# A change to a kernel

A Trainium2 kernel in raw Bass. Each change is traced through the code before it is run; then its result is given, and at the end why.

## The inputs

The reference program's inputs, by name, type and shape:

~~~text
x: float32 [2, 1024, 256]
ctx_1024: float32 [2, 64, 256]
mask_BxSxS2_ik1: int32 [2, 1024, 64]
L0_xattn_Wq: float32 [256, 256]
L0_xattn_bq: float32 [256]
L0_xattn_Wk: float32 [256, 256]
L0_xattn_bk: float32 [256]
L0_xattn_Wv: float32 [256, 256]
L0_xattn_bv: float32 [256]
L0_xattn_Wo: float32 [256, 256]
L0_xattn_bo: float32 [256]
L0_ffn_P_w: float32 [64, 256]
L0_ffn_U1: float32 [12, 64]
L0_ffn_U2: float32 [12, 64]
L0_ffn_U3: float32 [12, 64]
L0_ffn_W1: float32 [12, 256, 256]
L0_ffn_W2: float32 [12, 256, 256]
L0_ffn_b2: float32 [12, 256]
~~~

## The kernel

This version passes the check below. Parts that the changes do not touch are left out, as marked.

~~~python
from contextlib import ExitStack
import concourse.bass as bass
from concourse import mybir
ALU = mybir.AluOpType
ACT = mybir.ActivationFunctionType
AX_X = mybir.AxisListType.X
F32 = mybir.dt.float32
F32R = mybir.dt.float32r
BF16 = mybir.dt.bfloat16
I32 = mybir.dt.int32
U32 = mybir.dt.uint32
P = 128
MASKED = -2.0 ** 99
# ... lines 14 to 16 left out
def xattn_ffn_kernel(nc: bass.Bass, x, mask, ctx_t, wq_t, bq, wk_t, bk, wv_t, bv, wo_t, bo,
                     p_w, u_t, w1_t, w2_t, b2, out):
    BATCH, SEQ, D = x.shape
    KEYS = mask.shape[2]
    HEADS = 16
    DK = D // HEADS
    C = D // P
    TPB = SEQ // P
    T = BATCH * TPB
    EXPERTS = w1_t.shape[1]
    PAIRS = EXPERTS // 2
    ROUTES = 3 * EXPERTS
    HPC = P // DK
    HP = HEADS // 2
    VW = DK + 1
    CHUNKS = 2 * PAIRS
    RING = 3
    SCALE = float(DK) ** -0.5
    assert 2 * KEYS == P and C == 2 and EXPERTS % 2 == 0 and CHUNKS == T - 4
    def later(t, n):
        return not isinstance(t, int) or t >= n
    def slot1(t):
# ... lines 39 to 46 stand in the diff
    with ExitStack() as ctx:
        def sb(name, shape, dt=F32):
            return ctx.enter_context(nc.sbuf_tensor(name, shape, dt))
        def sem(name):
            return ctx.enter_context(nc.semaphore(name))
        x_all = sb("x_all", [P, T, D])
        mask_all = sb("mask_all", [P, T, KEYS], I32)
        ctx_sb = sb("ctx_sb", [P, C, BATCH * KEYS])
        wk_sb = sb("wk_sb", [P, C, D])
        wq_sb = sb("wq_sb", [P, C, D])
        wv_sb = sb("wv_sb", [P, C, D])
        wo_sb = sb("wo_sb", [P, C, D])
        bq_sb = sb("bq_sb", [P, C])
        bk_sb = sb("bk_sb", [P, C])
        bv_sb = sb("bv_sb", [P, D])
# ... lines 62 to 68 stand in the diff
        head_of = sb("head_of", [P, HPC])
        iota_e = sb("iota_e", [P, EXPERTS])
        minus_half = sb("minus_half", [P, 1])
# ... lines 72 to 74 left out
        ident_b = sb("ident_b", [P, P], BF16)
        mask_bias = sb("mask_bias", [P, T, KEYS], BF16)
        ctx_dup = sb("ctx_dup", [P, C, BATCH, 2, KEYS])
        kt = sb("kt", [P, C, BATCH * KEYS])
        kt_h = sb("kt_h", [P, C, BATCH * KEYS])
        kt_l = sb("kt_l", [P, C, BATCH * KEYS])
        kbd_h = sb("kbd_h", [P, C, BATCH, HPC, KEYS], F32R)
        kbd_l = sb("kbd_l", [P, C, BATCH, HPC, KEYS], F32R)
# ... lines 83 to 90 stand in the diff
        mean_var = sb("mean_var", [P, 2])
        var_eps = sb("var_eps", [P, 1])
        rstd = sb("rstd", [P, 1])
        xn = sb("xn", [P, D])
# ... lines 95 to 97 left out
        s_d = sb("s_d", [P, HEADS, KEYS])
        s_max = sb("s_max", [P, HEADS])
        prob = sb("prob", [P, HEADS, KEYS])
        prob_t = sb("prob_t", [P, HP, P])
        r_sum = sb("r_sum", [P, HEADS])
        a_n = sb("a_n", [P, D])
# ... lines 104 to 109 stand in the diff
        top = sb("top", [P, 3, 8])
        top_i = sb("top_i", [P, 3, 8], U32)
        top_d = sb("top_d", [P, 3, TOP_K])
        top_e = sb("top_e", [P, 3 * TOP_K])
        e_sum = sb("e_sum", [P, 3])
        e_rec = sb("e_rec", [P, 3])
        top_w = sb("top_w", [P, 3, TOP_K])
        at_e = sb("at_e", [P, 3, EXPERTS, TOP_K])
# ... lines 118 to 124 stand in the diff
        h = sb("h", [P, D])
        h_h = sb("h_h", [P, C, P], F32R)
        h_l = sb("h_l", [P, C, P], F32R)
        banks = ctx.enter_context(nc.psum_tensor("banks", [P, 8, 512], F32))
        ps_s = banks[:, 0:2, :].rearrange("p b (h k) -> p (b h) k", k=KEYS)
        ps_pt = banks[:, 2:4, :].rearrange("p b n -> p (b n)").rearrange("p (j t) -> p j t", t=P)
        ps_v = banks[:, 4, 0:HP * 2 * VW]
        ps_x = banks[:, 5, 0:D].rearrange("p (c t) -> p c t", c=C)
        ps_a = banks[:, 6, 0:D].rearrange("p (c t) -> p c t", c=C)
        ps_o = banks[:, 6, 0:D]
        ps_q = banks[:, 7, 0:D].rearrange("p (c t) -> p c t", c=C)
# ... lines 136 to 151 stand in the diff
        xb_ready = sem("xb_ready")
        bn_done, stats_ready, xn_ready = sem("bn_done"), sem("stats_ready"), sem("xn_ready")
        xt_done, xt_copied = sem("xt_done"), sem("xt_copied")
        q_done, q_hi, q_ready = sem("q_done"), sem("q_hi"), sem("q_ready")
        s_done, s_maxed, s_ready = sem("s_done"), sem("s_maxed"), sem("s_ready")
        p_ready, pt_done, pt_copied = sem("p_ready"), sem("pt_done"), sem("pt_copied")
        pv_done, sum_rec, a_ready = sem("pv_done"), sem("sum_rec"), sem("a_ready")
        at_done, a_hi, a_lo = sem("at_done"), sem("a_hi"), sem("a_lo")
        o_done, x2_ready = sem("o_done"), sem("x2_ready")
# ... lines 161 to 168 stand in the diff
        acc = sem("acc")
        h_ready, ht_done, h_hi, h_lo = sem("h_ready"), sem("ht_done"), sem("h_hi"), sem("h_lo")
        stored = sem("stored")
        x_dram = x.rearrange("b (p j) d -> b p j d", j=TPB)
        out_dram = out.rearrange("b (p j) d -> p b j d", j=TPB)
        mask_dram = mask.rearrange("b (p j) k -> b p j k", j=TPB)
        rows = lambda w: w.rearrange("(c p) n -> p c n", c=C)
        w_dram = [w.rearrange("(c p) e o -> p c (e o)", c=C) for w in (w1_t, w2_t)]
# ... lines 177 to 198 stand in the diff
                    sp.wait_ge(w_split, n - RING + 1)
                sp.dma_start(stage[:, n % RING, :, :],
                             w_dram[layer][:, :, pair * 2 * D:(pair + 1) * 2 * D]).then_inc(w_in[n % RING], 16)
            def store(b, j, sums):
                sp.wait_ge(acc, sums)
                sp.dma_start(out_dram[:, b, j, :], x_all[:, j + b * TPB, :]).then_inc(stored, 16)
            for b in range(BATCH):
                with sp.Fori(0, TPB if b < BATCH - 1 else TPB - 1) as j:
                    store(b, j, 2 * SUMS * j + (2 * SUMS * b * TPB + 3 * SUMS))
            store(BATCH - 1, TPB - 1, 2 * SUMS * T)
            sp.wait_ge(stored, 16 * T)
        @block.gpsimd
        def _(pool):
            pool.memset(ident[:, :], 0.0).then_inc(consts_set, 1)
            pool.memset(ones[:, :], 1.0).then_inc(consts_set, 1)
            pool.memset(head_of[:, :], 1.0).then_inc(consts_set, 1)
            pool.memset(minus_half[:, :], -0.5).then_inc(consts_set, 1)
            pool.memset(eps[:, :], LN_EPS).then_inc(consts_set, 1)
            pool.memset(euler[:, :], EULER).then_inc(consts_set, 1)
            pool.iota(iota_e[:, :], pattern=[[1, EXPERTS]], base=0, channel_multiplier=0,
                      allow_small_or_imprecise_dtypes=True).then_inc(consts_set, 1)
            pool.wait_ge(consts_set, 7)
            pool.affine_select(out=ident[:, :], in_=ident[:, :], compare_op=ALU.not_equal, fill=1.0, base=0,
                               pattern=[[-1, P]], channel_multiplier=1).then_inc(consts_set, 1)
            pool.affine_select(out=head_of[:, :], in_=head_of[:, :], compare_op=ALU.is_ge, fill=0.0, base=0,
                               pattern=[[-DK, HPC]], channel_multiplier=1).then_inc(consts_set, 1)
# ... lines 225 to 230 stand in the diff
                pool.wait_ge(var, t + 1)
                pool.tensor_tensor(rstd[:, :], var_eps[:, :], minus_half[:, :], ALU.pow).then_inc(out_sem, 1)
            def add_output_bias(t):
                pool.wait_ge(xn_ready, t + 1)
                pool.tensor_tensor(x_all[:, t, :], x_all[:, t, :], bo_sb[:, :], ALU.add).then_inc(xb_ready, 1)
            def split_weights(n, slot):
                pool.wait_ge(w_hi, n + 1)
                pool.tensor_tensor(w_l[:, n, :, :], stage[:, slot, :, :], w_h[:, n, :, :].bitcast(F32),
                                   ALU.subtract).then_inc(w_split, 1)
# ... lines 240 to 249 stand in the diff
                    split_weights(g * RING + r, r)
            for n in range(CHUNKS - RING, CHUNKS):
                if n < CHUNKS - 1:
                    attention(n + 5)
                else:
                    add_output_bias(T - 1)
                    inverse_deviation(0, stats2_ready, var2_ready, rstd2_ready)
                split_weights(n, n % RING)
            def exponentials(t):
# ... lines 259 to 270 stand in the diff
                    act.wait_ge(q_done, t)
                nc.scalar.activation(xn_t[:, :, :], ps_x, ACT.Copy).then_inc(xt_copied, 1)
            def q_high(t):
                act.wait_ge(q_done, t + 1)
                if later(t, 1):
                    act.wait_ge(s_done, t)
                for c in range(C):
                    nc.scalar.activation(q_h[:, c, :], ps_q[:, c, :], ACT.Identity,
                                         bias=bq_sb[:, c:c + 1]).then_inc(q_hi, 1)
            def exp_scores(t):
                act.wait_ge(s_ready, t + 1)
                if later(t, 1):
                    act.wait_ge(pt_done, 2 * t)
                nc.scalar.activation(prob[:, :, :], s_d[:, :, :], ACT.Exp).then_inc(p_ready, 1)
            def copy_pt(t):
                if later(t, 1):
                    act.wait_ge(pv_done, t)
                for half in range(2):
                    act.wait_ge(pt_done, 2 * t + half + 1)
                    j = half * HP // 2
                    nc.scalar.activation(prob_t[:, j:j + HP // 2, :], ps_pt[:, j:j + HP // 2, :],
                                         ACT.Copy).then_inc(pt_copied, 1)
            def a_high(t):
                act.wait_ge(at_done, t + 1)
# ... lines 295 to 310 stand in the diff
            copy_xt(3)
            def attention(t):
                copy_pt(t)
                a_high(t - 1)
                q_high(t + 2)
                exp_scores(t + 1)
            def split_weights(g, r):
                act.wait_ge(w_in[r], g * 16 + 16)
                nc.scalar.activation(w_h[:, g * RING + r, :, :], stage[:, r, :, :], ACT.Copy).then_inc(w_hi, 1)
            attention(1)
            copy_xt(4)
            with act.Fori(0, CHUNKS // RING - 1) as g:
                for r in range(RING):
                    attention(g * RING + (r + 2))
                    split_weights(g, r)
                    copy_xt(g * RING + (r + 5))
            for r in range(RING):
                attention(T - 2 - RING + r)
# ... lines 329 to 342 stand in the diff
            def copy_c3t(t):
                act.wait_ge(c3t_done, t + 1)
                nc.scalar.activation(c3_t[:, :], ps_c3, ACT.Copy).then_inc(c3t_copied, 1)
            def gelu(t, acc_count):
                act.wait_ge(acc, acc_count)
                if later(t, 1):
                    act.wait_ge(ht_done, t)
                nc.scalar.activation(h[:, :], h_in[:, :], ACT.Gelu).then_inc(h_ready, 1)
            gelu(0, SUMS)
            def experts(t):
# ... lines 353 to 359 stand in the diff
            h_high(T - 2)
            copy_c3t(T - 2)
            gelu(T - 1, SUMS * 2 * (T - 1))
# ... lines 363 to 365 left out
        def _(dve):
            def statistics(t, src, done, ready):
                dve.bn_stats(bn[:, :], src[:, t, :]).then_inc(done, 1)
# ... lines 369 to 371 left out
            def normalise(t, src, dst, rstd_sem, ready):
                dve.wait_ge(rstd_sem, t + 1)
                dve.tensor_scalar(dst[:, :], src[:, t, :], mean_var[:, 0:1], rstd[:, 0:1],
                                  ALU.subtract, ALU.mult).then_inc(ready, 1)
            def stats1(t):
                statistics(t, x_all, bn_done, stats_ready)
            def normalise1(t):
                if later(t, 1):
                    dve.wait_ge(xt_done, t)
                normalise(t, x_all, xn, rstd_ready, xn_ready)
# ... lines 382 to 384 left out
            def q_low(t):
# ... lines 386 to 388 left out
                for c in range(C):
                    ins = dve.scalar_tensor_tensor(out=q_l[:, c, :], in0=ps_q[:, c, :], scalar=bq_sb[:, c:c + 1],
                                                   in1=q_h[:, c, :].bitcast(F32), op0=ALU.add, op1=ALU.subtract)
                ins.then_inc(q_ready, 1)
# ... lines 393 to 395 left out
            def subtract_max(t):
# ... lines 397 to 399 left out
                dve.tensor_tensor(s_d[:, :, :], ps_s, s_max[:, :].unsqueeze(2).to_broadcast([P, HEADS, KEYS]),
                                  ALU.subtract).then_inc(s_ready, 1)
            def divide_by_sum(t):
                dve.wait_ge(pv_done, t + 1)
                pv = ps_v.rearrange("p (h v) -> p h v", v=VW)
                dve.reciprocal(r_sum[:, :], pv[:, :, DK]).then_inc(sum_rec, 1)
                dve.wait_ge(sum_rec, t + 1)
                if later(t, 1):
                    dve.wait_ge(at_done, t)
                dve.tensor_tensor(a_n[:, :].rearrange("p (h v) -> p h v", v=DK), pv[:, :, 0:DK],
                                  r_sum[:, :].unsqueeze(2).to_broadcast([P, HEADS, DK]),
                                  ALU.mult).then_inc(a_ready, 1)
            def a_low(t):
                dve.wait_ge(a_hi, t + 1)
                if later(t, 1):
                    dve.wait_ge(o_done, t)
                dve.tensor_tensor(a_l[:, :, :], ps_a, a_h[:, :, :].bitcast(F32), ALU.subtract).then_inc(a_lo, 1)
            def add_attention(t):
                dve.wait_ge(o_done, t + 1)
                dve.wait_ge(xb_ready, t + 1)
                o = ps_o_last if isinstance(t, int) and t == T - 1 else ps_o
                dve.tensor_tensor(x_all[:, t, :], o, x_all[:, t, :], ALU.add).then_inc(x2_ready, 1)
            dve.wait_ge(x_in[0], 16)
# ... lines 423 to 429 stand in the diff
            dve.wait_ge(kt_done, 1)
            for c in range(C):
                dve.tensor_scalar(kt[:, c, :], banks[:, 0, c * P:(c + 1) * P], bk_sb[:, c:c + 1], SCALE,
                                  ALU.add, ALU.mult).then_inc(setup_dve, 1)
            dve.wait_ge(setup_dve, 3)
# ... lines 435 to 458 stand in the diff
                for side in range(2):
                    r = slice(side * KEYS, (side + 1) * KEYS)
                    v = banks[r, 2 + b, 0:D].rearrange("p (j s v) -> p j s v", s=2, v=DK)[:, :, side, :]
# ... lines 462 to 468 stand in the diff
            normalise1(2)
            stats1(3)
            max_scores(1)
# ... lines 472 to 490 stand in the diff
                subtract_max(t + 1)
                a_low(t - 1)
                q_low(t + 2)
                normalise1(t + 3)
                divide_by_sum(t)
# ... lines 496 to 509 stand in the diff
            def find_top(t):
                n = ROUTE_STEPS * t
                dve.wait_ge(z_done, t + 1)
                dve.tensor_copy(z_sb[:, :, :].rearrange("p r e -> p (r e)"), ps_z).then_inc(route, 1)
# ... lines 514 to 518 left out
                if later(t, 1):
                    dve.wait_ge(e_ready, t)
                dve.tensor_tensor(top_d[:, :, :], top[:, :, 0:TOP_K],
                                  top[:, :, 0:1].to_broadcast([P, 3, TOP_K]), ALU.subtract).then_inc(route, 1)
                for r in range(3):
                    dve.max_index(top_i[:, r, :], top[:, r, :], z_sb[:, r, :]).then_inc(route, 1)
            def combine_weights(t):
                n = ROUTE_STEPS * t + ROUTE_INDEX
                dve.wait_ge(route, n)
                dve.tensor_tensor(at_e[:, :, :, :],
                                  top_i[:, :, 0:TOP_K].unsqueeze(2).to_broadcast([P, 3, EXPERTS, TOP_K]),
                                  iota_e[:, :].unsqueeze(1).unsqueeze(3).to_broadcast([P, 3, EXPERTS, TOP_K]),
                                  ALU.is_equal).then_inc(route, 1)
# ... lines 532 to 537 left out
                dve.tensor_tensor(top_w[:, :, :], e, e_rec[:, :].unsqueeze(2).to_broadcast([P, 3, TOP_K]),
                                  ALU.mult).then_inc(route, 1)
                dve.wait_ge(route, n + 4)
                dve.tensor_tensor(w_at_e[:, :, :, :], at_e[:, :, :, :],
                                  top_w[:, :, :].unsqueeze(2).to_broadcast([P, 3, EXPERTS, TOP_K]),
                                  ALU.mult).then_inc(route, 1)
                dve.wait_ge(route, n + 5)
                if later(t, 1):
                    dve.wait_ge(c_moved, t)
                dve.tensor_reduce(c_new[:, :, :], w_at_e[:, :, :, :], AX_X, ALU.add).then_inc(route, 1)
            def move_weights(t):
                dve.wait_ge(route, ROUTE_STEPS * (t + 1))
                if later(t, 1):
                    dve.wait_ge(c3t_done, t)
                    dve.wait_ge(acc, SUMS * (2 * t + 1))
                dve.tensor_copy(c_cur[:, :, :], c_new[:, :, :]).then_inc(c_moved, 1)
            def sum_pair(slot, pair, weights, sums, added):
                dve.wait_ge(pair_done, PAIRS * slot + pair + 1)
                for e in (2 * pair, 2 * pair + 1):
                    product = banks[:, BANK[pair], (e % 2) * D:(e % 2 + 1) * D]
                    if pair == 0 and e >= added:
                        dve.tensor_scalar(sums[e % 2][:, :], product, weights[:, e:e + 1], None,
                                          ALU.mult).then_inc(acc, 1)
                        continue
                    if pair > 0:
                        dve.wait_ge(acc, SUMS * slot + e - 1)
                    dve.scalar_tensor_tensor(out=sums[e % 2][:, :], in0=product, scalar=weights[:, e:e + 1],
                                             in1=sums[e % 2][:, :], op0=ALU.mult, op1=ALU.add).then_inc(acc, 1)
# ... lines 566 to 579 stand in the diff
                dve.tensor_tensor(sum2[0][:, :], ps_y, x_all[:, t, :], ALU.add).then_inc(y_added, 1)
                dve.wait_ge(y_added, t + 1)
                dve.wait_ge(c_moved, t + 1)
            def layer2_pairs(t, pairs):
                for pair in pairs:
                    sum_pair(slot2(t), pair, c_cur[:, 1, :], sum2, 1)
                    if pair == PAIRS - 1:
                        last_sum(slot2(t), sum2, x_all[:, t, :])
            max_scores(T - 2)
            subtract_max(T - 2)
            statistics(0, x_all, bn2_done, stats2_ready)
            a_low(T - 4)
            q_low(T - 1)
# ... lines 593 to 602 stand in the diff
            add_attention(T - 3)
            combine_weights(0)
            normalise2(1)
            layer1_pairs(0, range(0, 2))
            a_low(T - 2)
            divide_by_sum(T - 1)
# ... lines 609 to 617 stand in the diff
            def experts(t, ahead=True):
                if ahead:
                    statistics(t + 2, x_all, bn2_done, stats2_ready)
                layer1_pairs(t + 1, range(0, 3))
                if ahead:
                    normalise2(t + 2)
                layer1_pairs(t + 1, range(3, 4))
                h_low(t)
                layer1_pairs(t + 1, range(4, PAIRS))
                start_layer2(t)
                layer2_pairs(t, range(0, 1))
                if ahead:
                    xf_low(t + 2)
# ... lines 631 to 633 left out
                layer2_pairs(t, range(4, PAIRS))
# ... lines 635 to 638 left out
            with dve.Fori(1, T - 2) as t:
# ... lines 640 to 643 left out
            layer2_pairs(T - 1, range(PAIRS))
        @block.tensor
        def _(pe):
            def split_product(dst, left, right):
                (lh, ll), (rh, rl) = left, right
                terms = [(c, a, b) for c in range(C) for a, b in ((lh, rh), (ll, rh), (lh, rl))]
                for i, (c, a, b) in enumerate(terms):
                    ins = pe.matmul(dst, a(c), b(c), start=(i == 0), stop=(i == len(terms) - 1))
                return ins
# ... lines 653 to 659 stand in the diff
                                        ctx_sb[:, c, :], start=(c == 0), stop=(c == C - 1))
                ins.then_inc(kt_done, 1)
            def values_project():
                pe.wait_ge(v_in, 16)
                pe.wait_ge(setup_dve, 1)
                for b in range(BATCH):
                    for c in range(C):
                        ins = pe.matmul(banks[:, 2 + b, 0:D], ctx_dup[:, c, b, :, :].rearrange("p s k -> p (s k)"),
# ... lines 668 to 674 stand in the diff
                ins.then_inc(g_done, 1)
            def transpose_x(t):
                pe.wait_ge(xn_ready, t + 1)
                if later(t, 1):
                    pe.wait_ge(xt_copied, t)
                for c in range(C):
                    ins = pe.transpose(ps_x[:, c, :], xn[:, c * P:(c + 1) * P], ident[:, :])
                ins.then_inc(xt_done, 1)
            def queries(t):
                pe.wait_ge(xt_copied, t + 1)
                if later(t, 1):
                    pe.wait_ge(q_ready, t)
                for m in range(C):
                    for c in range(C):
                        ins = pe.matmul(ps_q[:, m, :], wq_sb[:, c, m * P:(m + 1) * P], xn_t[:, c, :],
                                        start=(c == 0), stop=(c == C - 1))
                ins.then_inc(q_done, 1)
            def scores(t, b):
# ... lines 693 to 695 left out
                for c in range(C):
# ... lines 697 to 702 left out
                    ins = pe.matmul(banks[:, c, :], q_h[:, c, :], kl, start=False, stop=True)
                ins.then_inc(s_done, 1)
            def transpose_probs(t):
# ... lines 706 to 708 left out
                for half in range(2):
                    for j in range(half * HP // 2, (half + 1) * HP // 2):
                        ins = pe.transpose(ps_pt[:, j, :], prob[:, 2 * j:2 * j + 2, :].rearrange("p h k -> p (h k)"),
                                           ident[:, :])
                    ins.then_inc(pt_done, 1)
            def weigh_values(t, b):
                if later(t, 1):
                    pe.wait_ge(a_ready, t)
                for half in range(2):
                    pe.wait_ge(pt_copied, 2 * t + half + 1)
                    for j in range(half * HP // 2, (half + 1) * HP // 2):
                        ins = pe.matmul(ps_v[:, j * 2 * VW:(j + 1) * 2 * VW], prob_t[:, j, :], v_ext[:, b, j, :],
                                        start=True, stop=True)
                ins.then_inc(pv_done, 1)
            def transpose_a(t):
                pe.wait_ge(a_ready, t + 1)
                if later(t, 1):
                    pe.wait_ge(x2_ready, t)
                for c in range(C):
                    ins = pe.transpose(ps_a[:, c, :], a_n[:, c * P:(c + 1) * P], ident[:, :])
                ins.then_inc(at_done, 1)
            def output_project(t):
                pe.wait_ge(a_lo, t + 1)
                o = ps_o_last if isinstance(t, int) and t == T - 1 else ps_o
                split_product(o, (whole(a_h), whole(a_l)), (whole(wo_h), whole(wo_l))).then_inc(o_done, 1)
            def transpose_xf(t):
                pe.wait_ge(xf_ready, t + 1)
# ... lines 736 to 766 stand in the diff
                        pe.wait_ge(acc, SUMS * slot - SUMS + 2 * pair + 2)
                    n = layer * PAIRS + pair
# ... lines 769 to 788 stand in the diff
            transpose_x(3)
            pe.wait_ge(setup_dve, SETUP)
            def attention(t, b, b_next):
                scores(t + 1, b_next)
                transpose_probs(t)
                transpose_a(t - 1)
# ... lines 795 to 802 stand in the diff
            attention(T - 3, BATCH - 1, BATCH - 1)
            transpose_xf(0)
            scores(T - 1, BATCH - 1)
            transpose_probs(T - 2)
            transpose_a(T - 3)
            logits(0)
            weigh_values(T - 2, BATCH - 1)
            output_project(T - 3)
            pe.wait_ge(w_split, PAIRS)
            pe.wait_ge(s_ready, T)
            expert_pairs(0, range(0, 2), xf_parts, 0)
            transpose_probs(T - 1)
            transpose_a(T - 2)
            weigh_values(T - 1, BATCH - 1)
            output_project(T - 2)
            expert_pairs(0, range(2, 4), xf_parts, 0)
            transpose_a(T - 1)
            expert_pairs(0, range(4, 5), xf_parts, 0)
            pe.wait_ge(a_lo, T)
            expert_pairs(0, range(5, PAIRS), xf_parts, 0)
            transpose_xf(1)
            output_project(T - 1)
            logits(1)
            pe.wait_ge(w_split, CHUNKS)
            def experts(t, ahead=True):
                expert_pairs(slot1(t + 1), range(0, 3), xf_parts, 0)
                transpose_h(t)
                transpose_c3(t)
                expert_pairs(slot1(t + 1), range(3, PAIRS), xf_parts, 0)
                expert_bias(t)
# ... lines 833 to 838 left out
                expert_pairs(slot2(t), range(3, PAIRS), h_parts, 1)
            experts(0)
            with pe.Fori(1, T - 2) as t:
# ... lines 842 to 847 left out
            expert_pairs(2 * T - 1, range(PAIRS), h_parts, 1)
_INS = ["x", "mask", "ctx_t", "wq_t", "bq", "wk_t", "bk", "wv_t", "bv", "wo_t", "bo", "p_w", "u_t", "w1_t", "w2_t", "b2"]
# ... lines 850 to 883 left out
~~~

## The check

Each version is built for the chip and then run in the instruction-level simulator with its race detector on. The run must end, and the outputs must be finite and agree with the reference within bounds. A version can fail by a data race, a semaphore race, a deadlock, NaN or inf, wrong values, a read of memory that it has not written, or a refusal by the build. The simulator fills memory that was never written with NaN and refuses most reads of bytes that still belong to an earlier tile.

## Change 1, to the kernel above

~~~diff
--- before.py
+++ after.py
@@ -39,8 +39,11 @@
         return 0 if isinstance(t, int) and t == 0 else 2 * t - 1
     def slot2(t):
         return 2 * T - 1 if isinstance(t, int) and t == T - 1 else 2 * t + 2
-    KBD = 5 + 2 * C * BATCH
-    SETUP = KBD + 9 + 4 * BATCH
+    KBD = 5 + 2 * C
+    V_SET = KBD + 2 * BATCH
+    SETUP = V_SET + 1
+    FIRST = 2
+    ROW = 32
     SUMS = EXPERTS + 1
     BANK = (0, 1, 2, 3, 4, 6)
     ROUTE_Z, ROUTE_TOP, ROUTE_EXP, ROUTE_INDEX, ROUTE_STEPS = 1, 4, 5, 8, 14
@@ -62,7 +65,7 @@
         bo_sb = sb("bo_sb", [P, D])
         pw_sb = sb("pw_sb", [p_w.shape[0], D])
         u_sb = sb("u_sb", [p_w.shape[0], ROUTES])
-        b2_sb = sb("b2_sb", [EXPERTS, D])
+        b2_sb = sb("b2_sb", [3 * ROW, D])
         stage = sb("stage", [P, RING, C, 2 * D])
         ident = sb("ident", [P, P])
         ones = sb("ones", [P, P])
@@ -83,8 +86,8 @@
         v_ext = sb("v_ext", [P, BATCH, HP, 2 * VW])
         wo_h = sb("wo_h", [P, C, D], F32R)
         wo_l = sb("wo_l", [P, C, D], F32R)
-        g_h = sb("g_h", [P, C, ROUTES], F32R)
-        g_l = sb("g_l", [P, C, ROUTES], F32R)
+        g = sb("g", [P, C, ROUTES])
+        b2_hhl = sb("b2_hhl", [3 * ROW, D], F32R)
         w_h = sb("w_h", [P, CHUNKS, C, 2 * D], F32R)
         w_l = sb("w_l", [P, CHUNKS, C, 2 * D], F32R)
         bn = sb("bn", [P, 6])
@@ -104,6 +107,7 @@
         a_h = sb("a_h", [P, C, P], F32R)
         a_l = sb("a_l", [P, C, P], F32R)
         xf = sb("xf", [P, D])
+        xf_t = sb("xf_t", [P, C, P])
         xf_h = sb("xf_h", [P, C, P], F32R)
         xf_l = sb("xf_l", [P, C, P], F32R)
         z_sb = sb("z_sb", [P, 3, EXPERTS])
@@ -118,7 +122,8 @@
         w_at_e = sb("w_at_e", [P, 3, EXPERTS, TOP_K])
         c_new = sb("c_new", [P, 3, EXPERTS])
         c_cur = sb("c_cur", [P, 3, EXPERTS])
-        c3_t = sb("c3_t", [EXPERTS, P])
+        c3_hlh = sb("c3_hlh", [P, 3, ROW])
+        c3_t = sb("c3_t", [3 * ROW, P], F32R)
         sum1 = [sb(f"sum1_{i}", [P, D]) for i in range(2)]
         sum2 = [sb(f"sum2_{i}", [P, D]) for i in range(2)]
         h_in = sb("h_in", [P, D])
@@ -136,16 +141,20 @@
         ps_o_last = banks[:, 7, P:P + D]
         ps_g = banks[:, 6, 0:C * ROUTES].rearrange("p (c r) -> p c r", c=C)
         ps_t = banks[:, 5, 0:D].rearrange("p (c t) -> p c t", c=C)
-        ps_c3 = banks[0:EXPERTS, 7, 0:P]
+        ps_c3 = banks[0:3 * ROW, 7, 0:P]
         ps_y = banks[:, 7, P:P + D]
         ps_z = banks[:, 7, P + D:P + D + ROUTES]
-        x_in = [sem(f"x_in{b}") for b in range(BATCH)]
-        k_in, q_in, mask_in, v_in, o_in, ffn_in = (sem(n) for n in ("k_in", "q_in", "mask_in", "v_in", "o_in", "ffn_in"))
+        x_in = [sem(f"x_in{i}") for i in range(3)]
+        k_in, q_in, v_in, o_in, ffn_in = (sem(n) for n in ("k_in", "q_in", "v_in", "o_in", "ffn_in"))
+        mask_in = [sem(f"mask_in{b}") for b in range(BATCH)]
+        ctx_in, bq_in = sem("ctx_in"), sem("bq_in")
         w_in = [sem(f"w_in{r}") for r in range(RING)]
         bv_in, bo_in = sem("bv_in"), sem("bo_in")
         consts_set = sem("consts_set")
         setup_dve = sem("setup_dve")
         kt_done, v_done, g_done = sem("kt_done"), sem("v_done"), sem("g_done")
+        ident_b_set, wo_hi, wo_lo = sem("ident_b_set"), sem("wo_hi"), sem("wo_lo")
+        mask_set, kbd1_set, b2_set = sem("mask_set"), sem("kbd1_set"), sem("b2_set")
         w_hi = sem("w_hi")
         w_split = sem("w_split")
         var_ready, rstd_ready = sem("var_ready"), sem("rstd_ready")
@@ -161,8 +170,9 @@
         bn2_done, stats2_ready, xf_ready = sem("bn2_done"), sem("stats2_ready"), sem("xf_ready")
         var2_ready, rstd2_ready = sem("var2_ready"), sem("rstd2_ready")
         xft_done, xf_hi, xf_lo = sem("xft_done"), sem("xf_hi"), sem("xf_lo")
+        xf_copied = sem("xf_copied")
         z_done, route, e_ready = sem("z_done"), sem("route"), sem("e_ready")
-        c_moved = sem("c_moved")
+        c_moved, c3_hi, c3_lo = sem("c_moved"), sem("c3_hi"), sem("c3_lo")
         c3t_done, c3t_copied, y_done = sem("c3t_done"), sem("c3t_copied"), sem("y_done")
         y_added = sem("y_added")
         pair_done = sem("pair_done")
@@ -177,22 +187,19 @@
         block = ctx.enter_context(nc.Block())
         @block.sync
         def _(sp):
-            sp.dma_start(x_all[:, 0:TPB, :], x_dram[0]).then_inc(x_in[0], 16)
-            sp.dma_start(ctx_sb[:, :, :], rows(ctx_t)).then_inc(k_in, 16)
+            sp.dma_start(x_all[:, 0:FIRST, :], x_dram[0][:, 0:FIRST, :]).then_inc(x_in[0], 16)
             sp.dma_start(wk_sb[:, :, :], rows(wk_t)).then_inc(k_in, 16)
-            sp.dma_start(bk_sb[:, :], bk).then_inc(k_in, 16)
             sp.dma_start(wq_sb[:, :, :], rows(wq_t)).then_inc(q_in, 16)
-            sp.dma_start(bq_sb[:, :], bq).then_inc(q_in, 16)
-            sp.dma_start(x_all[:, TPB:T, :], x_dram[1]).then_inc(x_in[1], 16)
             for b in range(BATCH):
-                sp.dma_start(mask_all[:, b * TPB:(b + 1) * TPB, :], mask_dram[b]).then_inc(mask_in, 16)
+                sp.dma_start(mask_all[:, b * TPB:(b + 1) * TPB, :], mask_dram[b]).then_inc(mask_in[b], 16)
             sp.dma_start(wv_sb[:, :, :], rows(wv_t)).then_inc(v_in, 16)
-            sp.dma_start(bv_sb[:, :], bv.partition_broadcast(P)).then_inc(bv_in, 16)
-            sp.dma_start(bo_sb[:, :], bo.partition_broadcast(P)).then_inc(bo_in, 16)
+            sp.dma_start(x_all[:, FIRST:TPB, :], x_dram[0][:, FIRST:TPB, :]).then_inc(x_in[1], 16)
             sp.dma_start(wo_sb[:, :, :], rows(wo_t)).then_inc(o_in, 16)
             sp.dma_start(pw_sb[:, :], p_w).then_inc(ffn_in, 16)
             sp.dma_start(u_sb[:, :], u_t).then_inc(ffn_in, 16)
-            sp.dma_start(b2_sb[:, :], b2).then_inc(ffn_in, 16)
+            for i in range(3):
+                sp.dma_start(b2_sb[i * ROW:i * ROW + EXPERTS, :], b2).then_inc(ffn_in, 16)
+            sp.dma_start(x_all[:, TPB:T, :], x_dram[1]).then_inc(x_in[2], 16)
             for n in range(CHUNKS):
                 layer, pair = n // PAIRS, n % PAIRS
                 if n >= RING:
@@ -225,6 +232,11 @@
             pool.wait_ge(consts_set, 9)
             pool.affine_select(out=head_of[:, :], in_=head_of[:, :], compare_op=ALU.is_ge, fill=0.0, base=DK - 1,
                                pattern=[[DK, HPC]], channel_multiplier=-1).then_inc(consts_set, 1)
+            pool.memset(v_ext[:, :, :, :], 0.0).then_inc(consts_set, 1)
+            pool.wait_ge(consts_set, 11)
+            for side in range(2):
+                pool.memset(v_ext[side * KEYS:(side + 1) * KEYS, :, :, side * VW + DK], 1.0).then_inc(consts_set, 1)
+            pool.wait_ge(consts_set, 13)
             def inverse_deviation(t, stats, var, out_sem):
                 pool.wait_ge(stats, t + 1)
                 pool.tensor_tensor(var_eps[:, :], mean_var[:, 1:2], eps[:, :], ALU.add).then_inc(var, 1)
@@ -240,10 +252,42 @@
             def attention(t):
                 inverse_deviation(t, stats_ready, var_ready, rstd_ready)
                 add_output_bias(t - 1)
+            def mask_keys(b):
+                pool.wait_ge(mask_in[b], 16)
+                pool.tensor_scalar(mask_bias[:, b * TPB:(b + 1) * TPB, :], mask_all[:, b * TPB:(b + 1) * TPB, :],
+                                   0, MASKED, ALU.is_equal, ALU.mult).then_inc(mask_set, 1)
+            def place_keys(c):
+                for dst, src in ((kbd_h, kt_h), (kbd_l, kt_l)):
+                    pool.tensor_tensor(dst[:, c, 1, :, :],
+                                       src[:, c, KEYS:2 * KEYS].unsqueeze(1).to_broadcast([P, HPC, KEYS]),
+                                       head_of[:, :].unsqueeze(2).to_broadcast([P, HPC, KEYS]),
+                                       ALU.mult).then_inc(kbd1_set, 1)
             inverse_deviation(0, stats_ready, var_ready, rstd_ready)
+            inverse_deviation(1, stats_ready, var_ready, rstd_ready)
+            mask_keys(0)
+            inverse_deviation(2, stats_ready, var_ready, rstd_ready)
             pool.wait_ge(bo_in, 16)
-            for t in range(1, 5):
-                attention(t)
+            add_output_bias(0)
+            add_output_bias(1)
+            pool.wait_ge(setup_dve, 5)
+            place_keys(0)
+            attention(3)
+            place_keys(1)
+            mask_keys(1)
+            attention(4)
+            pool.wait_ge(wo_hi, 1)
+            pool.tensor_tensor(wo_l[:, :, :], wo_sb[:, :, :], wo_h[:, :, :].bitcast(F32),
+                               ALU.subtract).then_inc(wo_lo, 1)
+            pool.memset(b2_hhl[:, :].bitcast(F32), 0.0).then_inc(b2_set, 1)
+            pool.memset(c3_hlh[:, :, :], 0.0).then_inc(b2_set, 1)
+            pool.wait_ge(b2_set, 2)
+            pool.wait_ge(ffn_in, 80)
+            for i in range(3):
+                r = slice(i * ROW, i * ROW + EXPERTS)
+                pool.tensor_copy(b2_hhl[r, :], b2_sb[r, :]).then_inc(b2_set, 1)
+            pool.wait_ge(b2_set, 5)
+            pool.tensor_tensor(b2_hhl[r, :], b2_sb[r, :], b2_hhl[r, :].bitcast(F32), ALU.subtract).then_inc(b2_set, 1)
+            pool.wait_ge(b2_set, 6)
             with pool.Fori(0, CHUNKS // RING - 1) as g:
                 for r in range(RING):
                     attention(g * RING + (r + 5))
@@ -259,12 +303,33 @@
                 pool.wait_ge(route, ROUTE_STEPS * t + ROUTE_EXP)
                 pool.tensor_tensor(top_e[:, :], euler[:, :], top_d[:, :, :].rearrange("p r k -> p (r k)"),
                                    ALU.pow).then_inc(e_ready, 1)
+            def split_c3(t):
+                pool.wait_ge(c_moved, t + 1)
+                if later(t, 1):
+                    pool.wait_ge(c3t_done, t)
+                pool.tensor_tensor(c3_hlh[:, 0:3:2, 0:EXPERTS].bitcast(F32R),
+                                   c_cur[:, 2:3, :].to_broadcast([P, 2, EXPERTS]),
+                                   ones[:, 0:2 * EXPERTS].rearrange("p (k e) -> p k e", k=2),
+                                   ALU.mult).then_inc(c3_hi, 1)
+                pool.wait_ge(c3_hi, t + 1)
+                pool.tensor_tensor(c3_hlh[:, 1, 0:EXPERTS], c_cur[:, 2, :], c3_hlh[:, 0, 0:EXPERTS],
+                                   ALU.subtract).then_inc(c3_lo, 1)
             exponentials(0)
-            with pool.Fori(1, T) as t:
+            inverse_deviation(1, stats2_ready, var2_ready, rstd2_ready)
+            exponentials(1)
+            split_c3(0)
+            with pool.Fori(2, T) as t:
                 inverse_deviation(t, stats2_ready, var2_ready, rstd2_ready)
                 exponentials(t)
+                split_c3(t - 1)
+            split_c3(T - 1)
         @block.scalar
         def _(act):
+            act.dma_start(ctx_sb[:, :, :], rows(ctx_t)).then_inc(ctx_in, 16)
+            act.dma_start(bk_sb[:, :], bk).then_inc(ctx_in, 16)
+            act.dma_start(bq_sb[:, :], bq).then_inc(bq_in, 16)
+            act.dma_start(bv_sb[:, :], bv.partition_broadcast(P)).then_inc(bv_in, 16)
+            act.dma_start(bo_sb[:, :], bo.partition_broadcast(P)).then_inc(bo_in, 16)
             def copy_xt(t):
                 act.wait_ge(xt_done, t + 1)
                 if later(t, 1):
@@ -295,16 +360,25 @@
                 if later(t, 1):
                     act.wait_ge(o_done, t)
                 nc.scalar.activation(a_h[:, :, :], ps_a, ACT.Copy).then_inc(a_hi, 1)
-            def xf_high(t):
+            def xf_parts(t):
                 act.wait_ge(xft_done, t + 1)
-                nc.scalar.activation(xf_h[:, :, :], ps_t, ACT.Copy).then_inc(xf_hi, 1)
-            act.wait_ge(q_in, 32)
+                if later(t, 1):
+                    act.wait_ge(z_done, t)
+                    act.wait_ge(xf_lo, t)
+                nc.scalar.activation(xf_t[:, :, :], ps_t, ACT.Copy).then_inc(xf_copied, 1)
+                act.wait_ge(xf_copied, t + 1)
+                nc.scalar.activation(xf_h[:, :, :], xf_t[:, :, :], ACT.Copy).then_inc(xf_hi, 1)
+            act.wait_ge(consts_set, 8)
+            nc.scalar.activation(ident_b[:, :], ident[:, :], ACT.Copy).then_inc(ident_b_set, 1)
             copy_xt(0)
+            act.wait_ge(bq_in, 16)
             q_high(0)
             copy_xt(1)
             q_high(1)
             exp_scores(0)
             copy_xt(2)
+            act.wait_ge(o_in, 16)
+            nc.scalar.activation(wo_h[:, :, :], wo_sb[:, :, :], ACT.Copy).then_inc(wo_hi, 1)
             copy_pt(0)
             q_high(2)
             exp_scores(1)
@@ -329,14 +403,14 @@
                 split_weights(CHUNKS // RING - 1, r)
                 if r < RING - 1:
                     copy_xt(T + 1 - RING + r)
-            xf_high(0)
+            xf_parts(0)
             copy_pt(T - 2)
             a_high(T - 3)
             exp_scores(T - 1)
             copy_pt(T - 1)
             a_high(T - 2)
             a_high(T - 1)
-            xf_high(1)
+            xf_parts(1)
             def h_high(t):
                 act.wait_ge(ht_done, t + 1)
                 nc.scalar.activation(h_h[:, :, :], ps_t, ACT.Copy).then_inc(h_hi, 1)
@@ -353,7 +427,7 @@
                 h_high(t)
                 copy_c3t(t)
                 gelu(t + 1, SUMS * 2 * (t + 1))
-                xf_high(t + 2)
+                xf_parts(t + 2)
             experts(0)
             with act.Fori(1, T - 2) as t:
                 experts(t)
@@ -423,7 +497,7 @@
             stats1(0)
             normalise1(0)
             stats1(1)
-            dve.wait_ge(k_in, 48)
+            dve.wait_ge(ctx_in, 32)
             dve.tensor_copy(ctx_dup[:, :, :, :, :],
                             ctx_sb[:, :, :].rearrange("p c (b k) -> p (c b) k", b=BATCH).unsqueeze(2)
                             .to_broadcast([P, C * BATCH, 2, KEYS])).then_inc(setup_dve, 1)
@@ -435,24 +509,19 @@
             dve.tensor_copy(kt_h[:, :, :].bitcast(F32R), kt[:, :, :]).then_inc(setup_dve, 1)
             dve.wait_ge(setup_dve, 4)
             dve.tensor_tensor(kt_l[:, :, :], kt[:, :, :], kt_h[:, :, :], ALU.subtract).then_inc(setup_dve, 1)
+            normalise1(1)
             dve.wait_ge(setup_dve, 5)
             dve.wait_ge(consts_set, 10)
-            for b in range(BATCH):
-                for c in range(C):
-                    for dst, src in ((kbd_h, kt_h), (kbd_l, kt_l)):
-                        dve.tensor_tensor(dst[:, c, b, :, :],
-                                          src[:, c, b * KEYS:(b + 1) * KEYS].unsqueeze(1).to_broadcast([P, HPC, KEYS]),
-                                          head_of[:, :].unsqueeze(2).to_broadcast([P, HPC, KEYS]),
-                                          ALU.mult).then_inc(setup_dve, 1)
-            dve.wait_ge(mask_in, 32)
-            dve.tensor_scalar(mask_bias[:, :, :], mask_all[:, :, :], 0, MASKED, ALU.is_equal,
-                              ALU.mult).then_inc(setup_dve, 1)
-            dve.tensor_copy(ident_b[:, :], ident[:, :]).then_inc(setup_dve, 1)
+            for c in range(C):
+                for dst, src in ((kbd_h, kt_h), (kbd_l, kt_l)):
+                    dve.tensor_tensor(dst[:, c, 0, :, :],
+                                      src[:, c, 0:KEYS].unsqueeze(1).to_broadcast([P, HPC, KEYS]),
+                                      head_of[:, :].unsqueeze(2).to_broadcast([P, HPC, KEYS]),
+                                      ALU.mult).then_inc(setup_dve, 1)
             q_low(0)
-            normalise1(1)
+            dve.wait_ge(x_in[1], 16)
             stats1(2)
-            dve.memset(v_ext[:, :, :, :], 0.0).then_inc(setup_dve, 1)
-            dve.wait_ge(setup_dve, KBD + 3)
+            dve.wait_ge(consts_set, 13)
             dve.wait_ge(bv_in, 16)
             dve.wait_ge(v_done, 1)
             for b in range(BATCH):
@@ -462,7 +531,6 @@
                     bias = bv_sb[r, :].rearrange("p (j s v) -> p j s v", s=2, v=DK)[:, :, side, :]
                     dve.tensor_tensor(v_ext[r, b, :, side * VW:side * VW + DK], v, bias,
                                       ALU.add).then_inc(setup_dve, 1)
-                    dve.memset(v_ext[r, b, :, side * VW + DK], 1.0).then_inc(setup_dve, 1)
             max_scores(0)
             subtract_max(0)
             q_low(1)
@@ -472,19 +540,9 @@
             subtract_max(1)
             q_low(2)
             normalise1(3)
-            dve.wait_ge(o_in, 16)
-            dve.tensor_copy(wo_h[:, :, :], wo_sb[:, :, :]).then_inc(setup_dve, 1)
+            dve.wait_ge(g_done, 1)
+            dve.tensor_copy(g[:, :, :], ps_g).then_inc(setup_dve, 1)
             divide_by_sum(0)
-            dve.wait_ge(setup_dve, KBD + 12)
-            dve.tensor_tensor(wo_l[:, :, :], wo_sb[:, :, :], wo_h[:, :, :].bitcast(F32),
-                              ALU.subtract).then_inc(setup_dve, 1)
-            dve.wait_ge(g_done, 1)
-            for c in range(C):
-                dve.tensor_copy(g_h[:, c, :], ps_g[:, c, :]).then_inc(setup_dve, 1)
-            dve.wait_ge(setup_dve, KBD + 15)
-            for c in range(C):
-                dve.tensor_tensor(g_l[:, c, :], ps_g[:, c, :], g_h[:, c, :].bitcast(F32),
-                                  ALU.subtract).then_inc(setup_dve, 1)
             stats1(4)
             def attention(t):
                 max_scores(t + 1)
@@ -496,14 +554,14 @@
                 add_attention(t - 1)
             attention(1)
             stats1(5)
-            dve.wait_ge(x_in[1], 16)
+            dve.wait_ge(x_in[2], 16)
             with dve.Fori(2, T - 4) as t:
                 attention(t)
                 stats1(t + 4)
             attention(T - 4)
             def xf_low(t):
                 dve.wait_ge(xf_hi, t + 1)
-                dve.tensor_tensor(xf_l[:, :, :], ps_t, xf_h[:, :, :].bitcast(F32), ALU.subtract).then_inc(xf_lo, 1)
+                dve.tensor_tensor(xf_l[:, :, :], xf_t[:, :, :], xf_h[:, :, :].bitcast(F32), ALU.subtract).then_inc(xf_lo, 1)
             def h_low(t):
                 dve.wait_ge(h_hi, t + 1)
                 dve.tensor_tensor(h_l[:, :, :], ps_t, h_h[:, :, :].bitcast(F32), ALU.subtract).then_inc(h_lo, 1)
@@ -566,14 +624,14 @@
             def last_sum(slot, sums, dst):
                 dve.wait_ge(acc, SUMS * slot + EXPERTS)
                 dve.tensor_tensor(dst, sums[0][:, :], sums[1][:, :], ALU.add).then_inc(acc, 1)
-            def layer1_pairs(t, pairs):
+            def layer1_pairs(t, pairs, last=True):
                 for pair in pairs:
                     if pair == 0:
                         dve.wait_ge(route, ROUTE_STEPS * (t + 1))
                     if pair == 0 and later(t, 1):
                         dve.wait_ge(h_ready, t)
                     sum_pair(slot1(t), pair, c_new[:, 0, :], sum1, 0)
-                    if pair == PAIRS - 1:
+                    if pair == PAIRS - 1 and last:
                         last_sum(slot1(t), sum1, h_in[:, :])
             def start_layer2(t):
                 dve.wait_ge(y_done, t + 1)
@@ -593,10 +651,10 @@
             normalise(0, x_all, xf, rstd2_ready, xf_ready)
             divide_by_sum(T - 3)
             add_attention(T - 4)
+            xf_low(0)
             max_scores(T - 1)
             subtract_max(T - 1)
             a_low(T - 3)
-            xf_low(0)
             statistics(1, x_all, bn2_done, stats2_ready)
             find_top(0)
             divide_by_sum(T - 2)
@@ -609,9 +667,10 @@
             add_attention(T - 2)
             layer1_pairs(0, range(2, 3))
             a_low(T - 1)
-            layer1_pairs(0, range(3, PAIRS))
+            layer1_pairs(0, range(3, PAIRS), last=False)
             xf_low(1)
             add_attention(T - 1)
+            last_sum(0, sum1, h_in[:, :])
             find_top(1)
             move_weights(0)
             combine_weights(1)
@@ -653,7 +712,8 @@
             def whole(w):
                 return lambda c: w[:, c, :]
             def keys_project():
-                pe.wait_ge(k_in, 48)
+                pe.wait_ge(k_in, 16)
+                pe.wait_ge(ctx_in, 32)
                 for m in range(C):
                     for c in range(C):
                         ins = pe.matmul(banks[:, 0, m * P:(m + 1) * P], wk_sb[:, c, m * P:(m + 1) * P],
@@ -668,7 +728,7 @@
                                         wv_sb[:, c, :], start=(c == 0), stop=(c == C - 1))
                 ins.then_inc(v_done, 1)
             def router_weights():
-                pe.wait_ge(ffn_in, 48)
+                pe.wait_ge(ffn_in, 80)
                 for c in range(C):
                     ins = pe.matmul(ps_g[:, c, :], pw_sb[:, c * P:(c + 1) * P],
                                     u_sb[:, :], start=True, stop=True)
@@ -736,31 +796,34 @@
                 if later(t, 2):
                     pe.wait_ge(h_lo, t - 1)
                 else:
-                    pe.wait_ge(xf_lo if t else xt_copied, 1 if t else T)
+                    pe.wait_ge(xf_copied if t else xt_copied, 1 if t else T)
                 for c in range(C):
                     ins = pe.transpose(ps_t[:, c, :], xf[:, c * P:(c + 1) * P], ident[:, :])
                 ins.then_inc(xft_done, 1)
             def logits(t):
-                pe.wait_ge(xf_lo, t + 1)
+                pe.wait_ge(xf_copied, t + 1)
                 if later(t, 2):
                     pe.wait_ge(y_added, t - 1)
                 elif t == 1:
                     pe.wait_ge(x2_ready, T)
-                split_product(ps_z, (whole(xf_h), whole(xf_l)), (whole(g_h), whole(g_l))).then_inc(z_done, 1)
+                for c in range(C):
+                    ins = pe.matmul(ps_z, xf_t[:, c, :], g[:, c, :], start=(c == 0), stop=(c == C - 1))
+                ins.then_inc(z_done, 1)
             def transpose_h(t):
                 pe.wait_ge(h_ready, t + 1)
-                pe.wait_ge(xf_lo, min(t + 2, T) if isinstance(t, int) else t + 2)
+                n = min(t + 2, T) if isinstance(t, int) else t + 2
+                pe.wait_ge(xf_copied, n)
                 for c in range(C):
                     ins = pe.transpose(ps_t[:, c, :], h[:, c * P:(c + 1) * P], ident[:, :])
                 ins.then_inc(ht_done, 1)
             def transpose_c3(t):
-                pe.wait_ge(c_moved, t + 1)
+                pe.wait_ge(c3_lo, t + 1)
                 if later(t, 1):
                     pe.wait_ge(y_added, t)
-                pe.transpose(ps_c3, c_cur[:, 2, :], ident[:, :]).then_inc(c3t_done, 1)
+                pe.transpose(ps_c3, c3_hlh[:, :, :].rearrange("p k r -> p (k r)"), ident[:, :]).then_inc(c3t_done, 1)
             def expert_bias(t):
                 pe.wait_ge(c3t_copied, t + 1)
-                pe.matmul(ps_y, c3_t[:, :], b2_sb[:, :], start=True, stop=True).then_inc(y_done, 1)
+                pe.matmul(ps_y, c3_t[:, :], b2_hhl[:, :], start=True, stop=True).then_inc(y_done, 1)
             def expert_pairs(slot, pairs, left, layer):
                 for pair in pairs:
                     if later(slot, 1):
@@ -769,20 +832,22 @@
                     split_product(banks[:, BANK[pair], :], left,
                                   (lambda c: w_h[:, n, c, :], lambda c: w_l[:, n, c, :])).then_inc(pair_done, 1)
             xf_parts, h_parts = (whole(xf_h), whole(xf_l)), (whole(h_h), whole(h_l))
-            pe.wait_ge(consts_set, 10)
+            pe.wait_ge(consts_set, 8)
             transpose_x(0)
             keys_project()
-            pe.wait_ge(q_in, 32)
+            pe.wait_ge(q_in, 16)
             queries(0)
             transpose_x(1)
             values_project()
-            pe.wait_ge(setup_dve, KBD + 2)
+            pe.wait_ge(setup_dve, KBD)
+            pe.wait_ge(mask_set, 1)
+            pe.wait_ge(ident_b_set, 1)
             scores(0, 0)
             queries(1)
             router_weights()
             transpose_x(2)
             scores(1, 0)
-            pe.wait_ge(setup_dve, KBD + 3 + 4 * BATCH)
+            pe.wait_ge(setup_dve, V_SET)
             transpose_probs(0)
             queries(2)
             weigh_values(0, 0)
@@ -795,8 +860,12 @@
                 queries(t + 2)
                 weigh_values(t, b)
                 output_project(t - 1)
+            pe.wait_ge(wo_lo, 1)
             attention(1, 0, 0)
             transpose_x(4)
+            pe.wait_ge(kbd1_set, 2 * C)
+            pe.wait_ge(mask_set, BATCH)
+            pe.wait_ge(b2_set, 6)
             with pe.Fori(2, T - 3) as t:
                 attention(t, t // TPB, (t + 1) // TPB)
                 transpose_x(t + 3)
~~~

### Trace

**Step 1. The diff, hunk by hunk.**
- Constants: KBD, new V_SET, SETUP, FIRST = 2, ROW = 32.
- `b2_sb` grows to 96 rows; `g` replaces `g_h`/`g_l`; `b2_hhl`, `xf_t`, `c3_hlh` are new; `c3_t` becomes F32R with 96 rows.
- `ps_c3` covers partitions 0:96 of bank 7.
- Semaphores: three `x_in`, two `mask_in`, `ctx_in`, `bq_in`, `ident_b_set`, `wo_hi`/`wo_lo`, `mask_set`, `kbd1_set`, `b2_set`, `xf_copied`, `c3_hi`/`c3_lo`.
- Sync: x in three parts, b2 three times; five loads move to the scalar queue.
- Pool takes the `v_ext` constants, mask bias, batch 1 of kbd, `wo_l`, the b2 split and `split_c3`.
- Scalar takes `ident_b` and `wo_h`; `xf_high` becomes `xf_parts`.
- Vector: kbd batch 0 only, `normalise1(1)` earlier, a single `g` copy; `xf_low` reads `xf_t`; `xf_low(0)` and `last_sum(0)` move.
- Tensor: waits renumbered; `logits` becomes a plain product; `transpose_xf`, `transpose_h` and `logits` wait on `xf_copied`.

**Step 2. Sizes.** `BANK` has six entries, so PAIRS = 6 fits it: EXPERTS = 12, CHUNKS = 12, T = 16, TPB = 8, SUMS = 13.

**Step 3. Setup counts.** `setup_dve` runs: ctx_dup 1, kt 2 and 3, kt_h 4, kt_l 5, four kbd writes 9 = KBD, four v_ext writes 13 = V_SET, the g copy 14 = SETUP. `consts_set` runs 7, ident 8, head_of 9 and 10, the v_ext memset 11, two ones columns 13. Tensor needs only ident, hence 8. `ffn_in` gets 5 × 16 = 80. `b2_set` gets 2 memsets, 3 copies, 1 subtraction = 6. `kbd1_set` gets 4 = 2*C. All agree.

**Step 4. Do the split loads cover their reads?** Tiles 0 and 1 are under `x_in[0]`. `stats1(2)` follows `x_in[1]`. In the loop `stats1(t + 4)` starts at tile 6 and reaches tile 8 at t = 4, after `x_in[2]`. bq is covered by `bq_in` before `q_high(0)`, and bk and ctx by `ctx_in` 32. Closed by those waits.

**Step 5. v_ext.** Pool clears, waits 11, writes the ones columns, reaches 13. Vector waits 13 before its values, and tensor waits V_SET. The chain holds.

**Step 6. Can the startup lock?** Pool needs `stats_ready` 3 before its first bias add. `stats1(2)` needs `normalise1(1)` and `q_low(0)`, which need `rstd_ready` 2 and `q_hi`; none of these needs a bias add. `wo_lo` comes after pool `attention(4)`, which needs `stats_ready` 5, that is `stats1(4)` after `divide_by_sum(0)`. Tensor issues `weigh_values(0, 0)` before `wait_ge(wo_lo, 1)`. No cycle. `kbd1_set`, `mask_set` and `b2_set` need nothing from the tensor loop.

**Step 7. Bias product.** Blocks h, l, h of c3 meet h, h, l of b2, giving the three wanted terms. Padding is zeroed by `memset(c3_hlh)` and `memset(b2_hhl)`. After the copy loop `r` is rows 64:76, the low block. Starts 0, 32 and 64 are quadrant starts. Both matmul operands are F32R. Whether a builder check objects to the F32-bitcast memset is something the Trainium skill does not say.

**Step 8. c3 ordering.** `split_c3(t)` waits `c_moved` t + 1 and `c3t_done` t. `move_weights(t)` waits `c3t_done` t, which follows `c3_lo` t through `transpose_c3`. Pool does `exponentials(t)` before `split_c3(t - 1)`, and vector `find_top(1)` precedes `move_weights(0)`. No lock appears.

**Step 9. Buffers overwritten by xf_parts.** It waits `z_done` t and `xf_lo` t, so `xf_t` is free of `logits(t - 1)` and `xf_low(t - 1)`. Reuse is guarded.

**Step 10. Which wait now guards tensor's reads of xf_h and xf_l?** The removed `pe.wait_ge(xf_lo, t + 1)` in `logits` was that guard. Its replacement, `xf_copied`, fires before `xf_h` is written: the second activation comes after it. No printed tensor line waits on `xf_hi` or `xf_lo`, so another semaphore must imply them.

Tile 0: tensor waits `s_ready` T before `expert_pairs(0, ...)`. Vector now runs `xf_low(0)` before `subtract_max(T - 1)`. Implied.

Tile 1: `logits(1)` waits `x2_ready` T, and vector runs `xf_low(1)` before `add_attention(T - 1)`. Implied.

**Step 11. Tile 2, read in tensor `experts(1)`.** The first call is `expert_pairs(slot1(2), range(0, 3), xf_parts, 0)`, with slot = 3. Pair 0 waits acc ≥ 13·3 − 13 + 2 = 28. On vector, `layer2_pairs(0, range(0, 1))` is slot2(0) = 2, and its two sums raise acc to 27 and 28. Only after them comes `xf_low(2)`. So acc = 28 comes before the write of `xf_l`.

`logits(2)` waits `y_added` 1, raised in `start_layer2(0)`, earlier still. `transpose_xf(2)` waits `h_lo` 1, also earlier. The slot 2 pairs wait at most acc 13 + 12 = 25. `expert_bias(0)` waits `c3t_copied` 1, and scalar runs `copy_c3t(0)` before `xf_parts(2)`. `transpose_h(1)` and `transpose_c3(1)` come after pairs 0 to 2.

**Step 12. Could left-out lines close it?** The six hidden tensor lines in `experts` are unseen; the old code had its guard in `logits`, and the calls known by name are traced in step 11. The printed `expert_pairs` has only the acc wait. The left-out vector lines come after `xf_low(t + 2)` and cannot move it before acc 28.

**Step 13. Consequence.** The second term of pair 0, `(ll, rh)`, reads `xf_l` while vector may be about to write it or writing it. `xf_h` has the same gap, since `xf_copied` precedes `xf_hi`. A middle trip, tile 8 with slot 15: pair 0 waits acc 184, raised by pair 0 of slot 14, and `xf_low(8)` follows. The last, tile 15, is the same. The engines are independent, and the Trainium skill's overview page treats unsynchronised access to one memory as a real hazard. Old and new tile data could also mix, but the unordered access is met first.

**Step 14. Weighing.** Setup, bias split and deadlock checks close. The uncovered read of `xf_h` and `xf_l` by pair 0 of layer 1, for every tile from 2 on, stays open on the printed lines. Wrong values would be only a later effect. The expected result is a data race report in SBUF between tensor and vector or scalar. The residual doubt is a hidden wait in the left-out lines.

Verdict before the run: it fails with a data race (chance of passing: 14 in 100).

### Result

The version failed with a data race.

~~~text
RaceCondition: Single-core race (core 0)
READ(xf_h) without proper synchronization with prior op WRITE(xf_h) which is Activation instruction #141, but this READ is only synchronized with Activation instructions through #140.
Prior Instruction I-655 : ACT Activation wait:S[xf_copied]>=3 out=[dt.float32r@xf_h_set:[[256, 128], [1, 256]]] in=[dt.float32@xf_t_set:[[256, 128], [1, 256]], 0, 1, 0] func=ActivationFunctionType.Copy  update:S[xf_hi]++1
Current Instruction I-2103 :  PE Matmult wait:S[acc]>=R[PE_tmp_2100] out=[dt.float32@banks_set:[[4096, 128], [1, 512]]] in=[dt.float32r@w_h_set:[[12288, 128], [1, 512]], dt.float32r@xf_h_set:[[256, 128], [1, 128]]] start_tensor_calc=True stop_tensor_calc=False tile_size=(128, 128) tile_position=(0, 0) 
~~~

## Trying a fix

Steps 10 to 13 found this: the prior write, Activation #141 after `xf_copied` >= 3, is tile 2's `xf_h` copy; the current Matmult waits only on `acc`. Tensor needs `xf_lo` t + 2 before layer 1 of tile t + 1; `xf_low` waits `xf_hi`, so both halves are covered.

~~~diff
--- before.py
+++ after.py
@@ -895,4 +895,5 @@
             pe.wait_ge(w_split, CHUNKS)
             def experts(t, ahead=True):
+                pe.wait_ge(xf_lo, t + 2)
                 expert_pairs(slot1(t + 1), range(0, 3), xf_parts, 0)
                 transpose_h(t)
~~~

Count t + 2 is raised by `xf_low(t + 1)`, in vector `experts(t - 1)`, which needs only tensor work of that earlier trip, so no cycle appears. `experts(0)` finds 2 from the prologue, and tiles 0 and 1 keep `s_ready` T and `x2_ready` T. `logits` stays on `xf_copied`. The remaining risk is a later fault in the bias split or in the left-out loop lines that this race hid. Chance of passing: 85 in 100.

The patched version passed the check.

The run confirms the missing wait on the simulator (not run on a chip). The patch cures the fault: `xf_lo` t + 2 orders both halves before layer 1. It orders slightly more than is needed, since the first term, which reads `xf_h`, could start on `xf_hi` alone. The same wait could stand in `expert_pairs` for layer 0. That the needed tensor work lies in the earlier trip rests partly on left-out lines, where `transpose_xf(t + 1)` likely stands.

## Why change 1 failed

A read must be ordered after another engine's write of the buffer, by its own wait or by an earlier wait on its engine; this rule comes from the message and the code. Before change 1, `pe.wait_ge(xf_lo, t + 1)` in `logits` covered `xf_h` and `xf_l` of tile t for every later product on the tensor engine that reads them.

The Trainium skill's overview calls unsynchronised access by independent engines a real hazard. A chip could therefore use stale or mixed halves, depending on timing (not run).

The trace in hindsight. The trace's verdict was right. Steps 10, 11 and 13 decided it and hold: acc 28 for tile 2, 25 for the slot 2 pairs and 184 for tile 8 all recount correctly. Step 13 puts `xf_l` first and `xf_h` second; the message names `xf_h`, in the first term.

Step 9 closes only `xf_t`. Overwriting `xf_h` while tile t − 1 is still being read depends on where `transpose_xf` is called, in left-out lines; the patched version leaves that order unchanged. Step 12 rested on left-out tensor lines, and the message settles that no hidden wait covered the read. The patched version's pass also settles, for the checker, the F32 bitcast memset doubt of step 7.

To carry over. When a wait is removed or moved to another semaphore, as here to that of the first of several writes, list every later access that relied on the old wait, and check that something still orders each of them.
